# A change to a kernel

A Trainium2 kernel in raw Bass. Each change is traced through the code before it is run; then its result is given, and at the end why.

## The inputs

The reference program's inputs, by name, type and shape:

~~~text
L0_attn_x: float32 [8, 512, 256]
L0_attn_W_qkv: float32 [256, 768]
L0_attn_b_qkv: float32 [768]
L0_attn_W_proj: float32 [256, 256]
L0_attn_b_proj: float32 [256]
L0_ffn_gate_w: float32 [7, 256]
L0_ffn_expert_bias: float32 [7]
L0_ffn_sw1: float32 [256, 256]
L0_ffn_sb1: float32 [256]
L0_ffn_sw2: float32 [256, 256]
L0_ffn_sb2: float32 [256]
L0_ffn_rw1: float32 [7, 256, 256]
L0_ffn_rb1: float32 [7, 256]
L0_ffn_rw2: float32 [7, 256, 256]
L0_ffn_rb2: float32 [7, 256]
~~~

## The kernel

This version passes the check below. Parts that the changes do not touch are left out, as marked.

~~~python
from contextlib import ExitStack
import numpy as np
import concourse.bass as bass
from concourse import mybir
F32 = mybir.dt.float32
F32R = mybir.dt.float32r
U32 = mybir.dt.uint32
I32 = mybir.dt.int32
ALU = mybir.AluOpType
ACT = mybir.ActivationFunctionType
AX = mybir.AxisListType
P = 128
B, T, C = 8, 512, 256
HEADS = 16
DH = C // HEADS
TT = T // P
NT = B * TT
CH = C // P
TH = TT * HEADS
TC = TT * C
DIST = [0, 128, 256, 1, 2, 4, 8, 16, 32, 64]
ND = len(DIST)
WHOLE = 3
NSH = ND - WHOLE
COLUMN = [0, 8, 9, 1, 2, 3, 4, 5, 6, 7]
NEAR = 8
PIECES = {1: ((0, 112), (112, 15)), 2: ((0, 126),), 4: ((0, 112), (112, 12)), 8: ((0, 120),),
          16: ((0, 112),), 32: ((0, 96),), 64: ((0, 64),)}
E = 7
SHARED = E
EPS = 1e-5
SCALE = DH ** -0.5
TOK, WGT = C, C + 1
ROW = C + 2
RT = 70
SLOTS = RT * P
PACK = 7
XR = 8
KS = 4
VS = 4
GS = 2
BANKS = 5
YR = 4
PADS = 4
YLAG = 5
VLAG = 2
BIAS_ROWS = 2 * E + 4
assert RT >= 2 * NT + E - 1 and RT % PACK == 0
CONST = {}
_at = 0
for _name, _n in (("ident", P), ("mask", ND), ("before", P), ("ones", P),
                  ("edges", NT), ("tile_no", RT), ("nowhere", 1), ("rank0", E), ("expert", E),
                  ("token2", NT), ("row_expert", 1), ("row_hi", 1), ("row_lo", 1), ("octal", PACK),
                  ("minus_half", NT)):
    CONST[_name] = (_at, _n)
    _at += _n
NCONST = _at
def constants():
    c = np.zeros((P, NCONST), np.float32)
    p = np.arange(P)
    def put(name, v):
        at, n = CONST[name]
        c[:, at:at + n] = np.broadcast_to(np.asarray(v, np.float32), (P, n))
    put("ident", np.eye(P))
    far = np.zeros((P, ND))
    for i, d in enumerate(DIST):
        if d < P:
            far[:, COLUMN[i]] = np.where(p >= d, 0.0, -1e30)
    put("mask", far)
    put("before", p[:, None] < p[None, :])
    put("ones", np.ones((1, P)))
    put("edges", np.arange(NT)[None] * P)
    put("tile_no", np.arange(RT)[None])
    put("nowhere", np.full((1, 1), 2 * NT * P))
    put("rank0", (E - 1 - np.arange(E))[None])
    put("expert", np.arange(E)[None])
    put("token2", 2 * (np.arange(NT)[None] * P + p[:, None]))
    put("row_expert", np.where(p < 2 * E, p % E, np.where(p < 2 * E + 2, -1, np.where(p < BIAS_ROWS, -2, -3)))[:, None])
    put("row_hi", ((p < E) | (p == 2 * E) | (p == 2 * E + 2))[:, None])
    put("row_lo", (((p >= E) & (p < 2 * E)) | (p == 2 * E + 1) | (p == 2 * E + 3))[:, None])
    put("octal", 8.0 ** np.arange(PACK)[None])
    put("minus_half", np.full((1, NT), -0.5))
    return c
COST = dict(k=2, v=2, q=1, mix=0.5, proj=2, shup=1.7, shdn=2, tx=0.25, up=1, th=0.25, dn=1, yput=0, gsum=2.5)
def weave(main, fill, hold=0.0):
    total = sum(COST[s[0]] for s in fill) or 1
    out, done, n = [], 0.0, 0
    for i, s in enumerate(main):
        share = max(0.0, ((i + 1) / len(main) - hold) / (1 - hold))
        while n < len(fill) and done + COST[fill[n][0]] / 2 <= share * total:
            out.append(fill[n])
            done += COST[fill[n][0]]
            n += 1
        out.append(s)
    return out + fill[n:]
def tile_stages():
    out = []
    for i in range(RT + YLAG):
        if 0 <= i - YLAG < RT:
            out.append(("yput", i - YLAG))
        if 0 <= i - 3 < RT:
            out.append(("dn", i - 3))
        if 0 <= i - 2 < RT:
            out.append(("th", i - 2))
        if 0 <= i - 1 < RT:
            out.append(("up", i - 1))
        if i < RT:
            out.append(("tx", i))
    return out
TILES_AT = {2: 14, 3: 14, 4: 14, 5: 14, 6: 14}
INPUTS_AT = {3: 2, 4: 2, 5: 2, 6: 2}
SCATTERS_AT = {0: 22, 1: 42}
ENDS_AT = {7: 3, 8: 6}
def shared(b):
    return [("shup", b, 0), ("shup", b, 1), ("shdn", b, 0), ("shdn", b, 1)]
def combines():
    out = [("gload", b) for b in range(GS)]
    for b in range(B + 1):
        out += [("gsum", b, 0), ("gsum", b, 1)] if b < B else []
        out += [("comb", b - 1), ("store", b - 1)] if b else []
        out += [("gload", b - 1 + GS)] if b and b - 1 + GS < B else []
    return out
def attention(b):
    s = [("smul", b, 0)] if b < B else []
    for i in range(ND):
        if b < B:
            s += [("smul", b, i + 1)] if i + 1 < ND else []
            s += [("sred", b, i)]
            n = b * NSH + i - WHOLE + KS
            if i >= WHOLE and n < B * NSH:
                s += [("kshift", n // NSH, n % NSH + WHOLE)]
        if b == B or 0 < b and i < ND - 2:
            s += pv(b - 1, i)
    if b < B:
        s += [("sm1", b)]
    if 0 < b < B:
        s += pv(b - 1, ND - 2) + pv(b - 1, ND - 1)
    if b < B:
        s += [("sm2", b)]
    return s
def pv(b, i):
    n = b * NSH + i - WHOLE + VS - VLAG
    return [("pv", b, i)] + ([("vshift", n // NSH, n % NSH + WHOLE)] if i >= WHOLE and VS <= n < B * NSH else [])
def plan():
    s = []
    for b in range(B + 2):
        s += [("stat", b)] if b < B else []
        s += [("norm", b - 1), ("txn", b - 1, 0), ("txn", b - 1, 1)] if 0 <= b - 1 < B else []
        s += [("log", b - 2)] if 0 <= b - 2 < B else []
        s += [("tables",)] if b == B else []
    s += [("route",), ("k", 0, 0), ("k", 0, 1)] + [("q", 0, t) for t in range(TT)] + [("rcount", 0), ("rcount", 1)]
    s += [("kshift", 0, WHOLE + i) for i in range(KS)]
    s += shared(0)[:2] + [("rexp",)] + shared(0)[2:]
    s += [("v", 0, 0), ("v", 0, 1)] + shared(1) + [("vshift", 0, WHOLE + i) for i in range(VS)]
    tiles = tile_stages()
    ends = combines()
    inputs = list(range(B))
    scatters = [("scat", n) for n in range(2 * NT)]
    for b in range(B + 1):
        fill = []
        if b == 0:
            fill += [("k", 1, 0), ("k", 1, 1)] + shared(2) + shared(3) + shared(4)
        elif b < B:
            fill += [("v", b, 0), ("v", b, 1)]
        if b == 1:
            fill += shared(5) + shared(6) + shared(7)
        if 0 < b < B - 1:
            fill += [("k", b + 1, 0), ("k", b + 1, 1)]
        if b >= 2:
            fill += [("mix", b - 2, 0), ("mix", b - 2, 1), ("proj", b - 2, 0), ("proj", b - 2, 1)]
        n = TILES_AT.get(b, 0) * 5
        if b == B - 2:
            n = len(tiles)
        mine, tiles = tiles[:n], tiles[n:]
        if mine:
            step = max(1, len(mine) // (len(fill) + 1))
            merged = []
            for i, f in enumerate(fill):
                merged += mine[i * step:(i + 1) * step] + [f]
            fill = merged + mine[len(fill) * step:]
        main = attention(b)
        n = SCATTERS_AT.get(b, 0)
        if n:
            sc, scatters = scatters[:n], scatters[n:]
            per = -(-n // len(main))
            main = [x for i, st in enumerate(main) for x in [st] + sc[i * per:(i + 1) * per]] + sc[len(main) * per:]
        n = INPUTS_AT.get(b, 0)
        if n:
            main[len(main) // 2:len(main) // 2] = [("xload", inputs.pop(0)) for _ in range(n)]
        n = ENDS_AT.get(b, 0)
        if n:
            early = ends.index(("store", n - 1)) + 1
            early, ends = ends[:early], ends[early:]
            while ends and ends[0][0] == "gload":
                early.append(ends.pop(0))
            at = -(-len(main) // (len(early) + 1))
            main = [x for i in range(len(early) + 1) for x in main[i * at:(i + 1) * at] + early[i:i + 1]]
        w = weave(main, fill, 0.75 if b == 2 else 0.0)
        if b < B - 1:
            at = w.index(("sm1", b))
            w[at:at] = [("q", b + 1, t) for t in range(TT)]
        s += w
        if b == 1:
            s += scatters + [("tload", m) for m in range(XR)]
    s += [("mix", B - 1, 0), ("mix", B - 1, 1), ("proj", B - 1, 0), ("proj", B - 1, 1)]
    s += ends
    return s
PLAN = plan()
assert len(set(PLAN)) == len(PLAN)
def counted(kinds):
    return {s: n for n, s in enumerate(x for x in PLAN if x[0] in kinds)}
FILLS = counted(("txn", "rcount", "k", "v", "mix", "proj", "shup", "shdn", "tx", "up", "th", "dn", "gsum"))
DVE_ADDS = {0}
def build(nc, x, w_qkv, w_proj, bias_rows, gate_t, expert_bias, w1, w2, sb1, consts, out, slots_dram, routed_dram, shared_dram):
    x_b = x.rearrange("b (t p) c -> b p t c", p=P)
    out_b = out.rearrange("b (t p) c -> b p t c", p=P)
    shared_b = shared_dram.rearrange("(b t p) c -> b p t c", p=P, t=TT)
    routed_b = routed_dram.rearrange("(b t p k) c -> b p t (k c)", p=P, t=TT, k=2)
    slots_t = slots_dram.rearrange("(j p) c -> j p c", p=P)
    with ExitStack() as ctx:
        def sb(name, shape, dt=F32):
            return ctx.enter_context(nc.sbuf_tensor(name, shape, dt))
        def bank(name, n=1):
            return ctx.enter_context(nc.psum_tensor(name, [P, 512 * n], F32))
        def sem(name):
            return ctx.enter_context(nc.semaphore(name))
        def flat(t):
            names = " ".join("abcd"[:len(t.shape) - 1])
            return t.rearrange(f"p {names} -> p ({names})")
        rows = sb("rows", [P, NT, ROW])
        xnt = sb("xnt", [P, B, CH * T])
        w1_e, w2_e = sb("w1_e", [P, E + 1, CH, C]), sb("w2_e", [P, E + 1, CH, C])
        wqkv = sb("wqkv", [P, CH, 3 * C])
        wp = sb("wp", [P, CH, C])
        cst = sb("cst", [P, NCONST])
        bs1 = sb("bs1", [P, CH])
# ... lines 237 to 239 left out
        dense_pick, qkv_pick = sb("dense_pick", [P, P], F32R), sb("qkv_pick", [P, P], F32R)
        kbuf = [sb(f"k{i}", [P, TT + 1, C]) for i in range(2)]
        vbuf = [sb(f"v{i}", [P, TT + 1, C]) for i in range(2)]
        kslot = [sb(f"kslot{i}", [P, TC]) for i in range(KS)]
        vslots = sb("vslots", [P, VS, TC])
        prod = [sb("prod_a", [P, TC]), sb("prod_b", [P, (TT - 1) * C])]
        part = [None, sb("part_a", [P, (TT - 1) * C]), sb("part_b", [P, (TT - 2) * C])]
        acc = [sb(f"acc{i}", [P, TT, C]) for i in range(2)]
        sco = sb("sco", [P, TH, ND])
        ex = sb("ex", [P, TH, ND])
        prb_far = sb("prb_far", [P, TH, ND - NEAR])
        red = sb("red", [P, 3, TH])
        mixt = sb("mixt", [P, CH, T])
# ... lines 253 to 267 left out
        rows_f = rows[:].rearrange("p a b -> p (a b)")
        vs_f = vslots[:].rearrange("p a b -> p (a b)")
        rk = [vs_f[:, i * 256:(i + 1) * 256] for i in range(8)]
        je = vs_f[:, 2048:2048 + RT * E].rearrange("p (j e) -> p j e", e=E)
        bias_in = kslot[0][0:BIAS_ROWS, 0:3 * C]
        bias_tmp = kslot[1][0:BIAS_ROWS, 0:3 * C]
        w1_f, w2_f = flat(w1_e[:]), flat(w2_e[:])
        zpad = vs_f[:, 2600:2600 + PADS * ROW].rearrange("p (a n) -> p a n", a=PADS)
        def comb(b):
            n = b % GS
            return (w1_f[:, n * 2 * TC:(n + 1) * 2 * TC].rearrange("p (t k c) -> p t k c", t=TT, k=2),
                    w2_f[:, n * TC:(n + 1) * TC], w2_f[:, (GS + n) * TC:(GS + n + 1) * TC],
                    rows_f[:, b * TC:(b + 1) * TC])
        def k(name):
            at, n = CONST[name]
            return cst[:, at:at + n]
        ident = k("ident")
        q_ps = bank("q_ps", 2)
# ... lines 286 to 290 left out
        small_in, bias_got, wqkv_in, wp_in, ws_in, experts_in = map(
            sem, ("small_in", "bias_got", "wqkv_in", "wp_in", "ws_in", "experts_in"))
        zeroed, pad_made, tok_made, filled = map(sem, ("zeroed", "pad_made", "tok_made", "filled"))
        dve_done, bias_made = sem("dve_done"), sem("bias_made")
        stat_done, mv_done, eps_added, rstd_done, nb_done, norm_done = map(
            sem, ("stat_done", "mv_done", "eps_added", "rstd_done", "nb_done", "norm_done"))
        log_done, lg_done = sem("log_done"), sem("lg_done")
        rank_done, gap_done, exp_done, route_done = map(sem, ("rank_done", "gap_done", "exp_done", "route_done"))
        scat = [sem(f"scat{i}") for i in range(4)]
        w2_put = sem("w2_put")
        d_full = [sem(f"d_full{i}") for i in range(BANKS)]
        d_free = [sem(f"d_free{i}") for i in range(BANKS)]
        q_done = sem("q_done")
        k_in = [sem(f"k_in{i}") for i in range(KS)]
        v_in = [sem(f"v_in{i}") for i in range(VS)]
        smul_done, sred_done, masked, maxed, shifted, exped, summed, inverted, normed = map(
            sem, ("smul_done", "sred_done", "masked", "maxed", "shifted", "exped", "summed", "inverted", "normed"))
        pv_done, pv_added = sem("pv_done"), sem("pv_added")
        sh_out = [sem("sh_out0"), sem("sh_out1")]
        xs_in = [sem(f"xs_in{i}") for i in range(XR)]
        y_out = [sem(f"y_out{i}") for i in range(YR)]
        g_in = [sem(f"g_in{i}") for i in range(B)]
        xo_in = [sem(f"xo_in{i}") for i in range(B)]
        sg_done, o_made = sem("sg_done"), sem("o_made")
        o_out = [sem(f"o_out{i}") for i in range(GS)]
        def full(eng, stage):
            n = FILLS[stage]
            eng.wait_ge(d_full[n % BANKS], n // BANKS + 1)
            return bank_d[n % BANKS], d_free[n % BANKS]
        def drained(eng, *stages):
            for stage in stages:
                n = FILLS[stage]
                eng.wait_ge(d_free[n % BANKS], n // BANKS + 1)
        def y_landed(eng, m):
            for j in range(min(YR, m + 1)):
                eng.wait_ge(y_out[j], 16 * ((m - j) // YR + 1))
        def ring(i, b):
            return b * NSH + i - WHOLE
        def landed(fills, n, size):
            return 16 * sum(len(PIECES[DIST[WHOLE + j % NSH]]) + 1 for j in range(n % size, n + 1, size))
        def near(b, i):
            return i < WHOLE
        block = ctx.enter_context(nc.Block())
        @block.sync
        def _(sp):
            def load_x(b):
                sp.dma_start(rows[:, b * TT:(b + 1) * TT, 0:C], x_b[b]).then_inc(x_in[b], 16)
            load_x(0)
            sp.dma_start(cst[:], consts).then_inc(cst_in, 16)
            load_x(1)
            sp.dma_start(bs1[:], sb1).then_inc(small_in, 16)
            sp.dma_start(gate[:], gate_t.rearrange("(c p) e -> p c e", p=P)).then_inc(small_in, 16)
            sp.dma_start(ebias[:], expert_bias.rearrange("(a e) -> a e", a=1).to_broadcast([P, E])).then_inc(small_in, 16)
            sp.dma_start(bias_in, bias_rows).then_inc(bias_got, 16)
            for b in range(2, B):
                load_x(b)
            sp.dma_start(wqkv[:], w_qkv.rearrange("(c p) n -> p c n", p=P)).then_inc(wqkv_in, 16)
            for raw, dst in ((w1, w1_e), (w2, w2_e)):
                sp.dma_start(dst[:, SHARED], raw[SHARED].rearrange("(c p) n -> p c n", p=P)).then_inc(ws_in, 16)
            sp.dma_start(wp[:], w_proj.rearrange("(c p) n -> p c n", p=P)).then_inc(wp_in, 16)
            sp.wait_ge(pad_made, 2)
            whole = RT // PADS * PADS
            sp.dma_start(slots_dram[0:whole * P].rearrange("(j p a) c -> p j (a c)", p=P, a=PADS),
                         flat(zpad).rearrange("p (j n) -> p j n", j=1).to_broadcast([P, whole // PADS, PADS * ROW]))\
                .then_inc(filled, 16)
            sp.dma_start(slots_dram[whole * P:].rearrange("(p a) c -> p (a c)", a=PADS),
                         flat(zpad[0:(RT - whole) * P // PADS])).then_inc(filled, 16)
            for raw, dst in ((w1, w1_e), (w2, w2_e)):
                sp.dma_start(dst[:, 0:E], raw[0:E].rearrange("e (c p) n -> p e c n", p=P)).then_inc(experts_in, 16)
            def shift(dst, src, d, signal):
                for at, n in PIECES[d]:
                    sp.dma_start(dst[d + at:d + at + n, :], flat(src[at:at + n, 1:TT + 1, :])).then_inc(signal, 16)
                sp.dma_start(dst[0:d, :], flat(src[P - d:P, 0:TT, :])).then_inc(signal, 16)
            def load_tile(m):
                if m >= XR:
                    sp.wait_ge(y_out[(m - XR) % YR], 16 * ((m - XR) // YR + 1))
                sp.dma_start(xs[:, m % XR, :], slots_t[m]).then_inc(xs_in[m % XR], 16)
            for kind, *a in PLAN:
                if kind == "kshift":
                    b, i = a
                    n = ring(i, b)
                    drained(sp, ("k", b, 0), ("k", b, 1))
                    if b == 0:
                        sp.wait_ge(zeroed, 2)
                        sp.wait_ge(bias_made, 2)
                    if n >= KS:
                        m = n - KS
                        sp.wait_ge(sred_done, m // NSH * ND + m % NSH + WHOLE + 1)
                    shift(kslot[n % KS], kbuf[b % 2], DIST[i], k_in[n % KS])
                if kind == "vshift":
                    b, i = a
                    n = ring(i, b)
                    drained(sp, ("v", b, 0), ("v", b, 1))
                    if b == 0:
                        sp.wait_ge(zeroed, 2)
                        sp.wait_ge(route_done, 1)
                        sp.wait_ge(filled, 32)
                    if n >= VS:
                        m = n - VS
                        sp.wait_ge(pv_added, m // NSH * (ND - 1) + m % NSH + WHOLE)
                    shift(vslots[:, n % VS, :], vbuf[b % 2], DIST[i], v_in[n % VS])
                if kind == "shdn":
                    b, j = a
                    drained(sp, ("shdn", b, j))
                    sp.dma_start(shared_b[b, :, 2 * j:2 * j + 2, :], shb[j].rearrange("p (t c) -> p t c", c=C))\
                        .then_inc(sh_out[j], 16)
                if kind == "tload":
                    m = a[0]
                    if m == 0:
                        for j in range(4):
                            sp.wait_ge(scat[j], 16 * NT // 2)
                    load_tile(m)
                if kind == "xload":
                    sp.dma_start(comb(a[0])[3].rearrange("p (t c) -> p t c", c=C), x_b[a[0]]).then_inc(xo_in[a[0]], 16)
                if kind == "gload":
                    b = a[0]
                    if b == 0:
                        y_landed(sp, RT - 1)
                    if b >= GS:
                        drained(sp, ("gsum", b - GS, 0), ("gsum", b - GS, 1))
                    y, sh, g, xo = comb(b)
                    sp.dma_start(y.rearrange("p t k c -> p t (k c)"), routed_b[b]).then_inc(g_in[b], 16)
                    sp.dma_start(sh.rearrange("p (t c) -> p t c", c=C), shared_b[b]).then_inc(g_in[b], 16)
                if kind == "store":
                    b = a[0]
                    sp.wait_ge(o_made, b + 1)
                    sp.dma_start(out_b[b], comb(b)[2].rearrange("p (t c) -> p t c", c=C)).then_inc(o_out[b % GS], 16)
                if kind == "yput" and a[0] >= 2 and a[0] - 2 + XR < RT:
                    load_tile(a[0] - 2 + XR)
            for j in range(GS):
                sp.wait_ge(o_out[j], 16 * B // GS)
        @block.gpsimd
        def _(pool):
            pool.memset(zpad, 0.0).then_inc(pad_made, 1)
            pool.wait_ge(cst_in, 16)
            pool.wait_ge(pad_made, 1)
            pool.tensor_copy(zpad[:, :, TOK:TOK + 1].rearrange("p t a -> p (t a)").bitcast(U32),
                             k("nowhere").to_broadcast([P, PADS])).then_inc(pad_made, 1)
            for i in range(2):
                pool.memset(kbuf[i][:, 0, :], 0.0)
                pool.memset(vbuf[i][:, 0, :], 0.0).then_inc(zeroed, 1)
            pool.tensor_copy(rows[:, :, TOK:TOK + 1].rearrange("p t a -> p (t a)").bitcast(U32), k("token2"))\
                .then_inc(tok_made, 1)
            def scatter(n):
                j, t = divmod(n, NT)
                if n == 0:
                    pool.wait_ge(filled, 32)
                    pool.wait_ge(norm_done, NT)
                    pool.wait_ge(route_done, 1)
                    pool.wait_ge(tok_made, 1)
                if j == 1 and t % (NT // 2) == 0:
                    h = t // (NT // 2)
                    pool.wait_ge(scat[h], 16 * NT // 2)
                    pool.tensor_copy(rows[:, t:t + NT // 2, WGT:WGT + 1].rearrange("p t a -> p (t a)"),
                                     weight[:, 1, t:t + NT // 2]).then_inc(w2_put, 1)
                    pool.tensor_scalar(rows[:, t:t + NT // 2, TOK:TOK + 1].rearrange("p t a -> p (t a)").bitcast(U32),
                                       k("token2")[:, t:t + NT // 2], 1.0, None, ALU.add).then_inc(w2_put, 1)
                    pool.wait_ge(w2_put, 2 * h + 2)
                pool.indirect_dma_start(slots_dram, bass.IndirectOffsetOnAxis(ap=where[:, j, t:t + 1], axis=0),
                                        rows[:, t, :], None, bounds_check=SLOTS - 1, oob_is_err=False)\
                    .then_inc(scat[2 * j + t // (NT // 2)], 16)
            for kind, *a in PLAN:
                if kind == "norm":
                    b = a[0]
                    part_of = slice(b * TT, (b + 1) * TT)
                    pool.wait_ge(mv_done, (b + 1) * TT)
                    pool.tensor_scalar(rstd[:, 0, part_of], mv[:, part_of, 1], EPS, None, ALU.add).then_inc(eps_added, 1)
                    pool.wait_ge(eps_added, b + 1)
                    pool.tensor_tensor(rstd[:, 1, part_of], rstd[:, 0, part_of], k("minus_half")[:, part_of], ALU.pow)\
                        .then_inc(rstd_done, 1)
                if kind == "scat":
                    scatter(a[0])
                if kind == "pv" and a[1] and a[0] not in DVE_ADDS:
                    b, i = a
                    lo = DIST[i] if i < WHOLE else 0
                    pool.wait_ge(pv_done, b * ND + i + 1)
                    pool.wait_ge(pv_added, b * (ND - 1) + i - 1)
                    src = part[i] if i < WHOLE else vslots[:, ring(i, b) % VS, :]
                    dst = flat(acc[b % 2][:])[:, lo // P * C:]
                    pool.tensor_tensor(dst, dst, src[:], ALU.add).then_inc(pv_added, 1)
                if kind == "yput":
                    m = a[0]
                    drained(pool, ("dn", m))
                    pool.indirect_dma_start(
                        routed_dram, bass.IndirectOffsetOnAxis(ap=xs[:, m % XR, TOK:TOK + 1].bitcast(U32), axis=0),
                        ys[:, m % YR, :], None, bounds_check=2 * NT * P - 1, oob_is_err=False)\
                        .then_inc(y_out[m % YR], 16)
        @block.scalar
        def _(act):
            act.wait_ge(small_in, 48)
            for stage in PLAN:
                kind, *a = stage
                if kind == "norm":
                    b = a[0]
                    act.wait_ge(nb_done, b + 1)
                    for t in range(b * TT, (b + 1) * TT):
                        act.activation(rows[:, t, 0:C], rows[:, t, 0:C], ACT.Identity, bias=rstd[:, 2, t:t + 1],
                                       scale=rstd[:, 1, t:t + 1]).then_inc(norm_done, 1)
                if kind == "txn":
                    b, c = a
                    src, free = full(act, stage)
                    act.activation(xnt[:, b, c * T:(c + 1) * T], src[:], ACT.Copy).then_inc(free, 1)
                if kind == "rexp":
                    act.wait_ge(gap_done, 1)
                    act.activation(weight[:, 1, :], rk[7][:, 0:NT], ACT.Exp).then_inc(exp_done, 1)
                if kind == "k":
                    b, j = a
                    src, free = full(act, stage)
                    if b >= 2:
                        act.wait_ge(sred_done, ND * (b - 1))
                    act.activation(flat(kbuf[b % 2][:, 1 + 2 * j:3 + 2 * j, :]), src[:], ACT.Copy).then_inc(free, 1)
                if kind == "v":
                    b, j = a
                    src, free = full(act, stage)
                    if b >= 2:
                        act.wait_ge(pv_done, ND * (b - 1))
                    act.activation(flat(vbuf[b % 2][:, 1 + 2 * j:3 + 2 * j, :]), src[:], ACT.Copy).then_inc(free, 1)
                if kind == "shup":
                    b, i = a
                    src, free = full(act, stage)
                    act.activation(hs[:, i], src[:], ACT.Gelu, bias=bs1[:, i:i + 1]).then_inc(free, 1)
                if kind == "shdn":
                    b, j = a
                    src, free = full(act, stage)
                    if b:
                        act.wait_ge(sh_out[j], 16 * b)
                    act.activation(shb[j], src[:], ACT.Copy).then_inc(free, 1)
                if kind == "sm1":
                    b = a[0]
                    act.wait_ge(shifted, b + 1)
                    act.activation(ex[:], ex[:], ACT.Exp, scale=SCALE).then_inc(exped, 1)
                if kind == "mix":
                    b, c = a
                    src, free = full(act, stage)
                    act.activation(mixt[:, c], src[:], ACT.Copy).then_inc(free, 1)
                if kind == "proj":
                    b, j = a
                    src, free = full(act, stage)
                    act.activation(xnt[:, b, j * T:(j + 1) * T], src[:], ACT.Copy).then_inc(free, 1)
                if kind == "tx":
                    m = a[0]
# ... lines 532 to 543 left out
                if kind == "dn":
                    m = a[0]
                    src, free = full(act, stage)
                    if m >= YR:
                        act.wait_ge(y_out[m % YR], 16 * (m // YR))
                    elif m < 2:
                        act.wait_ge(sh_out[1], 16 * B)
                    act.activation(ys[:, m % YR], src[:, 0:C], ACT.Copy, scale=xs[:, m % XR, WGT:WGT + 1]).then_inc(free, 1)
                if kind == "gsum":
                    b, j = a
                    src, free = full(act, stage)
                    if b >= GS and j == 0:
                        act.wait_ge(o_out[b % GS], 16 * (b // GS))
                    act.activation(comb(b)[2][:, j * T:(j + 1) * T], src[:], ACT.Silu).then_inc(free, 1)
        @block.vector
        def _(dve):
            count = [0]
            def step(ins):
                count[0] += 1
                ins.then_inc(dve_done, 1)
                dve.wait_ge(dve_done, count[0])
            def bias_tables():
# ... lines 566 to 572 left out
                dve.scalar_tensor_tensor(hi, hi.bitcast(F32), k("row_hi")[0:BIAS_ROWS], bias_tmp, ALU.mult, ALU.add)\
                    .then_inc(bias_made, 1)
                step(dve.tensor_scalar(kslot[2][:, 0:P], k("ones"), k("row_expert"), None, ALU.mult))
                step(dve.tensor_scalar(dense_pick[:], kslot[2][:, 0:P], -1.0, None, ALU.is_equal))
                dve.tensor_scalar(qkv_pick[:], kslot[2][:, 0:P], -2.0, None, ALU.is_equal).then_inc(bias_made, 1)
                dve.memset(sco[:], -1e30)
            def route():
# ... lines 580 to 584 left out
                def te(a):
                    return a[:, 0:NT * E].rearrange("p (t e) -> p t e", e=E)
                def row_e(a):
                    return a.rearrange("p (a e) -> p a e", a=1).to_broadcast([P, NT, E])
                rank, win, sel1, sel2, slot, tmp, total = map(te, rk[0:7])
                small = rk[7]
# ... lines 591 to 600 left out
                step(dve.tensor_reduce(weight[:, 1, :], tmp, AX.X, ALU.add))
                step(dve.tensor_reduce(weight[:, 0, :], lg[:], AX.X, ALU.max))
                dve.tensor_tensor(small[:, 0:NT], weight[:, 1, :], weight[:, 0, :], ALU.subtract).then_inc(gap_done, 1)
                ones_sum, free = full(dve, ("rcount", 1))
# ... lines 605 to 631 left out
                step(dve.tensor_reduce(tile_ef[:], je, AX.X, ALU.add))
                step(dve.tensor_scalar(tile_ef[:], tile_ef[:], float(E - 1), None, ALU.min))
                packed = rk[0][0:1, 0:RT].rearrange("p (a n) -> p a n", n=PACK)
                step(dve.tensor_tensor(packed, tile_ef[0:1, :].rearrange("p (a n) -> p a n", n=PACK),
# ... lines 636 to 645 left out
            def over_heads(a):
                return a.rearrange("p (h a) -> p h a", a=1)
            def score_product(b, i):
                if i < WHOLE:
                    return prod[i % 2][:, 0:TC - DIST[i] // P * C]
                return kslot[ring(i, b) % KS][:]
            for kind, *a in PLAN:
                if kind == "stat":
# ... lines 654 to 670 left out
                if kind == "smul":
                    b, i = a
                    lo = DIST[i] // P * C if i < WHOLE else 0
                    if i == 0:
                        dve.wait_ge(q_done, TT * (b + 1))
                        drained(dve, ("k", b, 0), ("k", b, 1))
                    if i < WHOLE:
                        used = b * ND + i - 1 if i == 2 else (b - 1) * ND + WHOLE - i
                        if used > 0:
                            dve.wait_ge(sred_done, used)
                        src = flat(kbuf[b % 2][:])[:, C:C + TC - lo]
                    else:
                        n = ring(i, b)
                        dve.wait_ge(k_in[n % KS], landed(PIECES, n, KS))
                        src = kslot[n % KS][:]
                    dve.tensor_tensor(score_product(b, i), q_ps[:, lo:TC], src, ALU.mult).then_inc(smul_done, 1)
                if kind == "sred":
                    b, i = a
                    first = DIST[i] // P * HEADS if i < WHOLE else 0
                    dve.wait_ge(smul_done, b * ND + i + 1)
                    dve.tensor_reduce(sco[:, first:TH, COLUMN[i]],
                                      score_product(b, i).rearrange("p (h n) -> p h n", n=DH), AX.X, ALU.add)\
                        .then_inc(sred_done, 1)
                if kind == "sm1":
                    b = a[0]
                    dve.wait_ge(sred_done, ND * (b + 1))
                    dve.tensor_tensor(sco[:, 0:HEADS, :], sco[:, 0:HEADS, :],
                                      k("mask").rearrange("p (a d) -> p a d", a=1).to_broadcast([P, HEADS, ND]), ALU.add)\
                        .then_inc(masked, 1)
                    dve.wait_ge(masked, b + 1)
                    dve.tensor_reduce(red[:, 0], sco[:], AX.X, ALU.max).then_inc(maxed, 1)
                    dve.wait_ge(maxed, b + 1)
                    dve.tensor_tensor(ex[:], sco[:], over_heads(red[:, 0]).to_broadcast([P, TH, ND]), ALU.subtract)\
                        .then_inc(shifted, 1)
                if kind == "sm2":
# ... lines 706 to 713 left out
                    if b:
                        dve.wait_ge(pv_added, (b - 1) * (ND - 1) + 2)
                    dve.tensor_tensor(prb_far[:], ex[:, :, NEAR:ND], inv.to_broadcast([P, TH, ND - NEAR]), ALU.mult)\
                        .then_inc(normed, 1)
                if kind == "pv":
                    b, i = a
                    first = DIST[i] // P * HEADS if i < WHOLE else 0
                    if i == 0:
                        dve.wait_ge(normed, 2 * b + 2)
                        drained(dve, ("v", b, 0), ("v", b, 1))
                    p = prb[:, :, COLUMN[i]] if COLUMN[i] < NEAR else prb_far[:, first:TH, COLUMN[i] - NEAR]
                    p = p.rearrange("p (h a) -> p h a", a=1).to_broadcast([P, TH - first, DH])
                    if i < WHOLE:
                        src = flat(vbuf[b % 2][:])[:, C:C + (TH - first) * DH]
                        if i == 0:
                            if b >= 2:
                                drained(dve, ("mix", b - 2, 0), ("mix", b - 2, 1))
                            dst = flat(acc[b % 2][:])
                        else:
                            if b:
                                dve.wait_ge(pv_added, (b - 1) * (ND - 1) + i)
                            dst = part[i][:]
                    else:
                        n = ring(i, b)
                        dve.wait_ge(v_in[n % VS], landed(PIECES, n, VS))
                        src = dst = vslots[:, n % VS, :]
                    dve.tensor_tensor(dst.rearrange("p (h n) -> p h n", n=DH), src.rearrange("p (h n) -> p h n", n=DH),
                                      p, ALU.mult).then_inc(pv_done, 1)
                    if b in DVE_ADDS and i:
                        lo = DIST[i] if i < WHOLE else 0
                        dve.wait_ge(pv_done, b * ND + i + 1)
                        dve.wait_ge(pv_added, b * (ND - 1) + i - 1)
                        to = flat(acc[b % 2][:])[:, lo // P * C:]
                        dve.tensor_tensor(to, to, dst, ALU.add).then_inc(pv_added, 1)
                if kind == "comb":
                    b = a[0]
                    y, sh, g, xo = comb(b)
                    drained(dve, ("gsum", b, 0), ("gsum", b, 1), ("proj", b, 0), ("proj", b, 1))
                    dve.wait_ge(xo_in[b], 16)
                    dve.tensor_tensor(g, g, xnt[:, b, :], ALU.mult).then_inc(sg_done, 1)
# ... lines 754 to 756 left out
        def _(pe):
            pe.wait_ge(cst_in, 16)
            def take(stage):
                n = FILLS[stage]
                if n >= BANKS:
                    pe.wait_ge(d_free[n % BANKS], n // BANKS)
                return bank_d[n % BANKS], d_full[n % BANKS]
            def tokens(o, left, right, pick, bias):
                pe.matmul(o, pick, bias, start=True, stop=False)
                for c in range(CH):
                    mm = pe.matmul(o, left(c), right(c), start=False, stop=c == CH - 1)
                return mm
            experts = {}
            for stage in PLAN:
# ... lines 771 to 778 left out
                if kind == "log":
                    b = a[0]
                    if b == 0:
                        pe.wait_ge(small_in, 48)
                    drained(pe, ("txn", b, 0), ("txn", b, 1))
                    for t in range(TT):
                        for c in range(CH):
# ... lines 786 to 794 left out
                if kind in ("k", "v"):
                    b, j = a
                    at = C if kind == "k" else 2 * C
                    dst, fullsem = take(stage)
                    if stage == ("k", 0, 0):
                        pe.wait_ge(wqkv_in, 16)
                        pe.wait_ge(bias_made, 2)
                    for n in range(2):
                        t = 2 * j + n
                        mm = tokens(dst[:, n * C:(n + 1) * C], lambda c: xnt[:, b, c * T + t * P:c * T + (t + 1) * P],
                                    lambda c: wqkv[:, c, at:at + C], qkv_pick[:], brow[:, at:at + C])
                    mm.then_inc(fullsem, 1)
                if kind == "q":
                    b, t = a
                    if b:
                        pe.wait_ge(smul_done, b * ND)
                    else:
                        pe.wait_ge(lg_done, 1)
                    tokens(q_ps[:, t * C:(t + 1) * C], lambda c: xnt[:, b, c * T + t * P:c * T + (t + 1) * P],
# ... lines 814 to 823 left out
                if kind == "shdn":
                    b, j = a
                    dst, fullsem = take(stage)
                    drained(pe, ("shup", b, 0), ("shup", b, 1))
                    for n in range(2):
                        t = 2 * j + n
# ... lines 830 to 832 left out
                if kind == "mix":
                    b, c = a
                    dst, fullsem = take(stage)
                    pe.wait_ge(pv_added, (ND - 1) * (b + 1))
                    for t in range(TT):
                        mm = pe.transpose(dst[:, t * P:(t + 1) * P], acc[b % 2][:, t, c * P:(c + 1) * P], ident)
                    mm.then_inc(fullsem, 1)
                if kind == "proj":
# ... lines 841 to 843 left out
                    dst, fullsem = take(stage)
                    drained(pe, ("mix", b, 0), ("mix", b, 1))
                    for n in range(2):
                        t = 2 * j + n
# ... lines 848 to 872 left out
                if kind == "th":
                    m = a[0]
                    drained(pe, ("up", m))
                    dst, fullsem = take(stage)
                    for c in range(CH):
                        mm = pe.transpose(dst[:, c * P:(c + 1) * P], hr[:, m % 2, c * P:(c + 1) * P], ident)
                    mm.then_inc(fullsem, 1)
                if kind == "up":
                    m = a[0]
                    drained(pe, ("tx", m))
                    dst, fullsem = take(stage)
                    tokens(dst[:, 0:C], lambda c: xs_t[:, m % 2, c * P:(c + 1) * P],
                           lambda c: w1_e[:, bass.ds(experts[m], 1), c, :].rearrange("p a n -> p (a n)"),
                           tile_row[:, m:m + 1].to_broadcast([P, P]), brow[:, 0:C]).then_inc(fullsem, 1)
                if kind == "dn":
                    m = a[0]
                    drained(pe, ("th", m))
                    dst, fullsem = take(stage)
                    tokens(dst[:, 0:C], lambda c: hr_t[:, m % 2, c * P:(c + 1) * P],
                           lambda c: w2_e[:, bass.ds(experts[m], 1), c, :].rearrange("p a n -> p (a n)"),
                           tile_row[:, m:m + 1].to_broadcast([P, P]), brow[:, C:2 * C]).then_inc(fullsem, 1)
def kernel(L0_attn_x, L0_attn_W_qkv, L0_attn_b_qkv, L0_attn_W_proj, L0_attn_b_proj, L0_ffn_gate_w,
# ... lines 895 to 912 left out
    for name, v in a.items():
        arrays[f"in_{name}"] = np.ascontiguousarray(v)
        args[name] = nc.dram_tensor(f"in_{name}", v.shape, F32, kind="ExternalInput").ap()
    args["out"] = nc.dram_tensor("out_x", (B, T, C), F32, kind="ExternalOutput").ap()
    args["slots_dram"] = nc.dram_tensor("slots", (SLOTS, ROW), F32, kind="Internal").ap()
    args["routed_dram"] = nc.dram_tensor("routed", (2 * NT * P, C), F32, kind="Internal").ap()
    args["shared_dram"] = nc.dram_tensor("shared", (NT * P, C), F32, kind="Internal").ap()
    build(nc, **args)
    r = run_bass_kernel_spmd(nc, [arrays], core_ids=[0])
    return r.results[0]["out_x"]
~~~

## The check

Each version is built for the chip and then run in the instruction-level simulator with its race detector on. The run must end, and the outputs must be finite and agree with the reference within bounds. A version can fail by a data race, a semaphore race, a deadlock, NaN or inf, wrong values, a read of memory that it has not written, or a refusal by the build. The simulator fills memory that was never written with NaN and refuses most reads of bytes that still belong to an earlier tile.

## Change 1, to the kernel above

~~~diff
--- before.py
+++ after.py
@@ -82,11 +82,11 @@
     put("minus_half", np.full((1, NT), -0.5))
     return c
 COST = dict(k=2, v=2, q=1, mix=0.5, proj=2, shup=1.7, shdn=2, tx=0.25, up=1, th=0.25, dn=1, yput=0, gsum=2.5)
-def weave(main, fill, hold=0.0):
+def weave(main, fill):
     total = sum(COST[s[0]] for s in fill) or 1
     out, done, n = [], 0.0, 0
     for i, s in enumerate(main):
-        share = max(0.0, ((i + 1) / len(main) - hold) / (1 - hold))
+        share = (i + 1) / len(main)
         while n < len(fill) and done + COST[fill[n][0]] / 2 <= share * total:
             out.append(fill[n])
             done += COST[fill[n][0]]
@@ -161,18 +161,19 @@
         if b == 0:
             fill += [("k", 1, 0), ("k", 1, 1)] + shared(2) + shared(3) + shared(4)
         elif b < B:
+            fill += [("k", b + 1, 0), ("k", b + 1, 1)] if b < B - 1 else []
             fill += [("v", b, 0), ("v", b, 1)]
         if b == 1:
             fill += shared(5) + shared(6) + shared(7)
-        if 0 < b < B - 1:
-            fill += [("k", b + 1, 0), ("k", b + 1, 1)]
         if b >= 2:
             fill += [("mix", b - 2, 0), ("mix", b - 2, 1), ("proj", b - 2, 0), ("proj", b - 2, 1)]
         n = TILES_AT.get(b, 0) * 5
         if b == B - 2:
             n = len(tiles)
         mine, tiles = tiles[:n], tiles[n:]
-        if mine:
+        if mine and b == min(TILES_AT):
+            fill = fill + mine
+        elif mine:
             step = max(1, len(mine) // (len(fill) + 1))
             merged = []
             for i, f in enumerate(fill):
@@ -195,7 +196,7 @@
                 early.append(ends.pop(0))
             at = -(-len(main) // (len(early) + 1))
             main = [x for i in range(len(early) + 1) for x in main[i * at:(i + 1) * at] + early[i:i + 1]]
-        w = weave(main, fill, 0.75 if b == 2 else 0.0)
+        w = weave(main, fill)
         if b < B - 1:
             at = w.index(("sm1", b))
             w[at:at] = [("q", b + 1, t) for t in range(TT)]
@@ -328,8 +329,10 @@
             return b * NSH + i - WHOLE
         def landed(fills, n, size):
             return 16 * sum(len(PIECES[DIST[WHOLE + j % NSH]]) + 1 for j in range(n % size, n + 1, size))
-        def near(b, i):
-            return i < WHOLE
+        def shift(eng, dst, src, d, signal):
+            for at, n in PIECES[d]:
+                eng.dma_start(dst[d + at:d + at + n, :], flat(src[at:at + n, 1:TT + 1, :])).then_inc(signal, 16)
+            eng.dma_start(dst[0:d, :], flat(src[P - d:P, 0:TT, :])).then_inc(signal, 16)
         block = ctx.enter_context(nc.Block())
         @block.sync
         def _(sp):
@@ -357,26 +360,11 @@
                          flat(zpad[0:(RT - whole) * P // PADS])).then_inc(filled, 16)
             for raw, dst in ((w1, w1_e), (w2, w2_e)):
                 sp.dma_start(dst[:, 0:E], raw[0:E].rearrange("e (c p) n -> p e c n", p=P)).then_inc(experts_in, 16)
-            def shift(dst, src, d, signal):
-                for at, n in PIECES[d]:
-                    sp.dma_start(dst[d + at:d + at + n, :], flat(src[at:at + n, 1:TT + 1, :])).then_inc(signal, 16)
-                sp.dma_start(dst[0:d, :], flat(src[P - d:P, 0:TT, :])).then_inc(signal, 16)
             def load_tile(m):
                 if m >= XR:
                     sp.wait_ge(y_out[(m - XR) % YR], 16 * ((m - XR) // YR + 1))
                 sp.dma_start(xs[:, m % XR, :], slots_t[m]).then_inc(xs_in[m % XR], 16)
             for kind, *a in PLAN:
-                if kind == "kshift":
-                    b, i = a
-                    n = ring(i, b)
-                    drained(sp, ("k", b, 0), ("k", b, 1))
-                    if b == 0:
-                        sp.wait_ge(zeroed, 2)
-                        sp.wait_ge(bias_made, 2)
-                    if n >= KS:
-                        m = n - KS
-                        sp.wait_ge(sred_done, m // NSH * ND + m % NSH + WHOLE + 1)
-                    shift(kslot[n % KS], kbuf[b % 2], DIST[i], k_in[n % KS])
                 if kind == "vshift":
                     b, i = a
                     n = ring(i, b)
@@ -388,7 +376,7 @@
                     if n >= VS:
                         m = n - VS
                         sp.wait_ge(pv_added, m // NSH * (ND - 1) + m % NSH + WHOLE)
-                    shift(vslots[:, n % VS, :], vbuf[b % 2], DIST[i], v_in[n % VS])
+                    shift(sp, vslots[:, n % VS, :], vbuf[b % 2], DIST[i], v_in[n % VS])
                 if kind == "shdn":
                     b, j = a
                     drained(sp, ("shdn", b, j))
@@ -490,6 +478,17 @@
                     b, c = a
                     src, free = full(act, stage)
                     act.activation(xnt[:, b, c * T:(c + 1) * T], src[:], ACT.Copy).then_inc(free, 1)
+                if kind == "kshift":
+                    b, i = a
+                    n = ring(i, b)
+                    drained(act, ("k", b, 0), ("k", b, 1))
+                    if b == 0:
+                        act.wait_ge(zeroed, 2)
+                        act.wait_ge(bias_made, 2)
+                    if n >= KS:
+                        m = n - KS
+                        act.wait_ge(sred_done, m // NSH * ND + m % NSH + WHOLE + 1)
+                    shift(act, kslot[n % KS], kbuf[b % 2], DIST[i], k_in[n % KS])
                 if kind == "rexp":
                     act.wait_ge(gap_done, 1)
                     act.activation(weight[:, 1, :], rk[7][:, 0:NT], ACT.Exp).then_inc(exp_done, 1)
~~~

### Trace

1. Hunks in order.
   - `weave` loses `hold`; `share` becomes `(i + 1) / len(main)`. This touches plan order only.
   - In `plan`, `("k", b + 1, 0/1)` now precedes `("v", b, ...)` in `fill`. At b = 2 the tile stages are appended after the fill instead of interleaved. This renumbers `FILLS`, so banks and `d_full`/`d_free` values shift together.
   - The weave call drops its hold of 0.75 at b = 2.
   - `near` is deleted, and `shift` moves to build scope with an `eng` argument.
   - The `kshift` branch leaves sync. Its waits there were `drained` k, `zeroed` 2, `bias_made` 2 and `sred_done`.
   - The `vshift` call gains `sp`.
   - Scalar gains the `kshift` branch with all four of those waits. It touches `kslot`, `kbuf` and `k_in`.

2. Names. No printed line calls `near`, and no printed call still passes `hold`. `shift(sp, ...)` and `shift(act, ...)` both match the new signature. The left-out lines cannot be checked for `near`. In the scalar body, `n` and `m` are locals set before use.

3. Legality of the issuer. The Trainium skill's page on DMA lists SP and ACT as the HWDGE issuers. These are plain fp32 SBUF-to-SBUF copies with no cast or accumulate. The piece shapes are unchanged, e.g. d = 1: (0,112), (112,15), plus the wrap of 1 row. Descriptor counts are small.

4. Self-deadlock is the main suspicion. Scalar drains the k banks itself: `act.activation(flat(kbuf...)).then_inc(free, 1)`. The new branch does `drained(act, ("k", b, 0), ("k", b, 1))`. If `("kshift", b+1, 3)` came before `("k", b+1, 1)` in `PLAN`, scalar would wait on its own later instruction. Where do they fall? In `attention(b)`, n = b*7 + i - 3 + 4, so (b+1, 3) first appears at i = 6.

5. First trips.
   - Prologue: k(0,0) and k(0,1) precede the four `kshift(0, ...)`.
   - b = 0: main has 10 smul, 10 sred, 7 kshift, sm1 and sm2, which is 29, plus 22 scatters = 51. The fill costs 4 + 3*7.4 = 26.2. k(1,1) is placed once 2 + 1 <= share*26.2, at item 6. The kshift at i = 6 comes after more than 20 items. Order holds.
   - b = 1: main has 10 + 10 + 7 + 10 pv + 5 vshift + 2 = 44, plus 42 scatters = 86. The fill costs 30.2. k(2,1) lands at share 0.0993, item 9; v(1,1) at 7/30.2, item 20. kshift(2,3) is beyond item 40.

6. b = 2. Main is 10 + 10 + 7 + 10 + 7 + 2 = 46. The fill is 13 plus about 35 of tile cost. k(3,1) needs share near 0.06, about item 3, and kshift(3,3) is item 28 (1 + 3*3 + 3*5 + 3). With the old hold of 0.75 this would have been reversed; the hunk removing `hold` closes that.

7. b = 3 to 6. `fill` has 8 entries and `mine` 70, so step = 70 // 9 = 7. The merged order is 7 tile stages, k0, 7 tile stages, k1. Seven stages cost at most about 4.5. k(b+1,1) is placed at (4.5 + 2 + 4.5 + 1)/48 = 0.25 at worst, item 12 of 48. The kshift is at item 28 or later, with the xloads inserted after 23. At b = 6, `len(tiles)` is 350 - 280 = 70, so the same numbers hold and k(7) is included. At b = 7, only kshift(7, 7..9) remain and k(7) is a whole pass earlier. No self-wait appears.

8. Can scalar block on DVE in a cycle? For n >= 4 the wait is `sred_done >= b*10 + i + 1`, the sred placed just before in the plan. DVE needs smul(b, i+1) before it, and that needs `k_in` of ring(i+1). Example b = 0, i = 3: kshift n = 4 waits for sred_done 4. DVE reaches it after smul(0,4), ring 1, whose kshift was in the prologue. At b = 3, i = 6: kshift n = 28 waits for 37. smul(3,7) uses ring 25, issued after sred(3,3). The last, n = 55, waits for sred(7,5) = 76, and smul(7,6) uses ring 52, issued after sred(7,2)'s slot, at sred(6,9). That last phrase needs correcting: n = 52 comes from b = 6 with 42 + i + 1 = 52, so i = 9, during b = 6. It is earlier in either case.

9. Are the other waits around it also backward in the plan?
   - Prologue kshift: `bias_made` 2 is already needed by PE for k(0,0), and `zeroed` depends only on pool work after `cst_in`. Neither needs a later scalar instruction. DVE's route waits for `rcount`, which PE reaches through k(0) and q(0). Scalar drains k(0) before its first kshift.
   - k(b+1) on scalar waits for `sred_done` ND*b, all of pass b-1. This is satisfied behind it.
   - v(b) waits for `pv_done` ND*(b-1), i.e. pv(b-2, ...), emitted in pass b-1.
   - The moved v(b): sync's vshift(b,3) comes at pv(b-1,8), after sm1. v(b,1) lands near item 7 at b = 2 and about item 21 to 25 at b = 3. It is always before.
   - mix(b-2) needs `pv_added` 9*(b-1), complete in pass b-1.

10. Tiles earlier at b = 2. PE waits on `xs_in`, whose loads are issued at `tload`, after all scatters and before pass 2. dn(0) waits for `sh_out[1]` 16*B, and shared(7) ends in pass 1's fill. dn(m) waits on `y_out` of yput(m-4), two groups earlier. load_tile(m) is at yput(m-6), ahead of tx(m). The relative order of tile stages is preserved. Lines of tx, up and th on scalar are partly left out.

11. Memory ordering of the moved DMA.
   - Read of `kbuf`: scalar's issue order alone would not suffice, but `drained(act, ...)` waits on completion increments.
   - Column 0 comes from pool memsets behind `zeroed` 2, waited at b = 0 by this same queue, which also covers `kbuf[1]`.
   - Overwrite of `kbuf`: k(b+1) waits for sred_done ND*b. Those sreds follow smuls that waited `k_in` at full multiples of 16 for every shift of b-1, so the old DMA reads have finished.
   - Overwrite of `kslot[n % 4]`: sred of n-4 follows its smul and in-place product, both finished.
   - `kslot[0..2]` scratch: `bias_made` 2 still stands.

12. Semaphores. `k_in[j]` is now incremented only from the scalar queue. Fill n cannot start until fill n-4 was fully waited, so `landed` sums are met by one set of increments. The four initial fills use four semaphores. `d_free` additions keep take order, because PE waits for n-BANKS before refilling.

13. Weighing. Every wait removed from sync reappears on scalar, and no sync stage printed relied on the kshift waits: vshift carries its own `zeroed`, and tload its own `scat` waits. The riskiest new access is the scalar DMA reading `kbuf[(b+1) % 2]` behind a wait on scalar's own drain. It is closed by `drained(act, ("k", b, 0), ("k", b, 1))` together with the fill that puts k first, item 12 at worst against item 28. The remaining doubt lies in left-out lines. The forecast is that the version should pass.

Verdict before the run: it passes the check (chance of passing: 88 in 100).

### Result

The version passed the check. It also gave the right result on a Trainium2 chip.

## Why change 1 passed

A near version deadlocked:

~~~text
DeadlockException: Deadlock detected!
simulate(): machine quiescent with 9 timeline(s) still parked — deadlock:
  Core 0: ACT waits for an instruction of its own.
  Core 0: ACT is stuck at I-1578 (EventSemaphore, just before kernel.py:333): d_free3 (Sem146) is 11 and must be >= 12. ACT I-1612 (Activation, kernel.py:499) would add 1, but comes 23 instructions after this wait, on the same engine; 70 more instructions would add to it.
[cut]
~~~

From that version to this one:

~~~diff
--- before.py
+++ after.py
@@ -83,9 +83,9 @@
     return c
 COST = dict(k=2, v=2, q=1, mix=0.5, proj=2, shup=1.7, shdn=2, tx=0.25, up=1, th=0.25, dn=1, yput=0, gsum=2.5)
-def weave(main, fill, hold=0.0):
+def weave(main, fill):
     total = sum(COST[s[0]] for s in fill) or 1
     out, done, n = [], 0.0, 0
     for i, s in enumerate(main):
-        share = max(0.0, ((i + 1) / len(main) - hold) / (1 - hold))
+        share = (i + 1) / len(main)
         while n < len(fill) and done + COST[fill[n][0]] / 2 <= share * total:
             out.append(fill[n])
@@ -162,9 +162,8 @@
             fill += [("k", 1, 0), ("k", 1, 1)] + shared(2) + shared(3) + shared(4)
         elif b < B:
+            fill += [("k", b + 1, 0), ("k", b + 1, 1)] if b < B - 1 else []
             fill += [("v", b, 0), ("v", b, 1)]
         if b == 1:
             fill += shared(5) + shared(6) + shared(7)
-        if 0 < b < B - 1:
-            fill += [("k", b + 1, 0), ("k", b + 1, 1)]
         if b >= 2:
             fill += [("mix", b - 2, 0), ("mix", b - 2, 1), ("proj", b - 2, 0), ("proj", b - 2, 1)]
@@ -173,5 +172,7 @@
             n = len(tiles)
         mine, tiles = tiles[:n], tiles[n:]
-        if mine:
+        if mine and b == min(TILES_AT):
+            fill = fill + mine
+        elif mine:
             step = max(1, len(mine) // (len(fill) + 1))
             merged = []
@@ -196,5 +197,5 @@
             at = -(-len(main) // (len(early) + 1))
             main = [x for i in range(len(early) + 1) for x in main[i * at:(i + 1) * at] + early[i:i + 1]]
-        w = weave(main, fill, 0.75 if b == 2 else 0.0)
+        w = weave(main, fill)
         if b < B - 1:
             at = w.index(("sm1", b))
~~~

Scalar now issues each k shift and also drains the k banks. `drained(act, ("k", b, 0), ("k", b, 1))` can therefore wait for a later instruction of its own queue. Safety rests on plan order. `kshift(b+1, 3)` comes at i = 6 of pass b, and `("k", b + 1, 0), ("k", b + 1, 1)` now stand ahead of v and the shared stages.

Pass 1: `main` holds 86 items, kshift(2,3) is item 51, and k(2,0) and k(2,1) land just before items 3 and 9.

The near version put k last in that fill, so k(2,0) waited until 27.2 of 30.2 was due, item 78. Counting fills there gives k(2,0) number 58, hence bank 3 and threshold 58 // 5 + 1 = 12. The message says exactly this: `d_free3` "is 11 and must be >= 12", with the adding Activation 23 instructions later "on the same engine".

The `hold` of 0.75 would have done the same in pass 2 (not run). No fill goes out until item 35 is due, while kshift(3,3) is item 28. Without it k(3,1) lands just before item 3. In passes 3 to 6, k(b+1,1) comes by item 12, before the kshift.

The rule comes from the code and the message: an engine's wait cannot be met by its own later instruction. While sync issued the shifts, a late k only delayed them.

The trace in hindsight. The forecast was right. Steps 4 to 7 decided it: they asked whether scalar could wait on its own later drain and placed k against kshift in every pass. Recounting confirms items 6, 9 and 20, the 46 items of pass 2 with kshift(3,3) at 28, and the step of 7. Step 6 named the hold as what would reverse the order; the near version's message stops one pass earlier, at k(2,0), where the moved `fill +=` line decides. Step 8 corrected its own slip about ring 52. Step 2 on `near`, step 9 on the route and step 10 on the tile stages leaned partly on left-out lines; the pass settles these for the checker, and the correct chip run agrees.

To carry over. When DMA issue moves to an engine that also performs the drains it waits for, compute for every pass where the generated plan puts the drain and the wait, because plan order that only cost time across two engines becomes a self-deadlock on one.
